# A change to a kernel

A Trainium2 kernel in Tile for eight cores. Each change is traced through the code before it is run; then its result is given, and at the end why.

## The inputs

From the reference program:

~~~python
kernel_name = 'mk_decoder_postln_d1_seqx_r4_8b5b1a'
~~~

The reference program's inputs, by name, type and shape, before any split over the cores:

~~~text
x: bfloat16 [16, 256, 256]
ctx_768: bfloat16 [16, 256, 192]
L0_attn_mu_k: bfloat16 [256]
L0_attn_mu_v: bfloat16 [256]
L0_attn_mu_r: bfloat16 [256]
L0_attn_Wk: bfloat16 [256, 256]
L0_attn_Wv: bfloat16 [256, 256]
L0_attn_Wr: bfloat16 [256, 256]
L0_attn_W_out: bfloat16 [256, 256]
L0_attn_w: bfloat16 [256]
L0_attn_u: bfloat16 [256]
L0_xattn_Wq: bfloat16 [256, 256]
L0_xattn_bq: bfloat16 [256]
L0_xattn_Wk: bfloat16 [192, 256]
L0_xattn_bk: bfloat16 [256]
L0_xattn_Wv: bfloat16 [192, 256]
L0_xattn_bv: bfloat16 [256]
L0_xattn_Wo: bfloat16 [256, 256]
L0_xattn_bo: bfloat16 [256]
L0_ffn_w_gate: bfloat16 [16, 256]
L0_ffn_w1_e: bfloat16 [16, 128, 256]
L0_ffn_w3_e: bfloat16 [16, 128, 256]
L0_ffn_w2_e: bfloat16 [16, 256, 128]
L0_ffn_w1_s: bfloat16 [256, 256]
L0_ffn_w3_s: bfloat16 [256, 256]
L0_ffn_w2_s: bfloat16 [256, 256]
~~~

## The kernel

This version passes the check below. Parts that the changes do not touch are left out, as marked.

~~~python
from contextlib import ExitStack
import concourse.bass as bass
import concourse.tile as tile
from concourse import mybir
from concourse.libnrt import PhysicalAddress, logical_to_physical_core_id
from concourse.masks import make_identity
BF = mybir.dt.bfloat16
F32 = mybir.dt.float32
ALU = mybir.AluOpType
ACTF = mybir.ActivationFunctionType
AX = mybir.AxisListType
CORES = ("core_a", "core_b", "hbm")
POOL, PE, ACT, DVE = (mybir.EngineType.Pool, mybir.EngineType.PE, mybir.EngineType.Activation, mybir.EngineType.DVE)
# ... lines 14 to 21 left out
def kernel(tc, ins, outs):
# ... lines 23 to 25 left out
    I = {k.replace("L0_", ""): v[tuple(slice(None) for _ in v.shape)] for k, v in ins.items()}
    with ExitStack() as es:
        con = es.enter_context(tc.sbuf_pool(name="con", bufs=1))
        wk = es.enter_context(tc.sbuf_pool(name="wk", bufs=2))
# ... lines 30 to 34 left out
        kM = con.tile([128, 2, 8, 512], BF, name="kM")
        vaug = con.tile([128, 4, 16, 17], BF, name="vaug")
        low = con.tile([128, 4, 4], F32, name="low")
        upp = con.tile([128, 4, 4], F32, name="upp")
        with tc.manual_schedule(engines={POOL}):
            for m, n in enumerate(("attn_mu_k", "attn_mu_v", "attn_mu_r", "attn_w", "attn_u")):
# ... lines 41 to 43 left out
                nc.gpsimd.dma_start(out=vec[m:m + 1, :], in_=I[n].unsqueeze(0))
            nc.gpsimd.memset(vaug[:, :, :, 16:17], 1.0)
            nc.gpsimd.memset(low[:], 0.0)
            nc.gpsimd.memset(upp[:], 0.0)
            for i in range(4):
                if i > 0:
                    nc.gpsimd.memset(low[:, i, 0:i], 1.0)
                if i < 3:
                    nc.gpsimd.memset(upp[:, i, i + 1:4], 1.0)
            nc.gpsimd.memset(kM[:].rearrange("p c h k -> p (c h k)").bitcast(F32), 0.0)
        wz = con.tile([128, 512], BF, name="wz")
        nc.vector.memset(wz[:], 0.0)
# ... lines 56 to 58 left out
        for m, n in enumerate(("attn_Wk", "attn_Wv", "attn_Wr", "attn_W_out")):
            (nc.scalar, nc.sync)[m % 2].dma_start(out=wa[:, m], in_=I[n].rearrange("(o p) d -> p o d", p=128))
        for m, n in enumerate(("xattn_bq", "xattn_bk", "xattn_bv")):
            nc.sync.dma_start(out=vec[5 + m:6 + m, :], in_=I[n].unsqueeze(0))
# ... lines 63 to 77 left out
            nc.sync.dma_start(out=we2[:, e], in_=I["ffn_w2_e"][e].rearrange("(o p) f -> p o f", p=128))
        for t, n in ((wqx, "xattn_Wq"), (wox, "xattn_Wo")):
            nc.sync.dma_start(out=t[:], in_=I[n].rearrange("(c p) d -> p c d", p=128))
        wg = con.tile([16, 256], BF, name="wg")
        nc.sync.dma_start(out=wg[:], in_=I["ffn_w_gate"][:, :])
        bo = con.tile([1, 256], BF, name="bo")
        nc.sync.dma_start(out=bo[:], in_=I["xattn_bo"].unsqueeze(0))
        wsh = con.tile([128, 3, 2, 256], BF, name="wsh")
        for m, n in enumerate(("ffn_w1_s", "ffn_w3_s", "ffn_w2_s")):
            nc.sync.dma_start(out=wsh[:, m], in_=I[n].rearrange("(o p) d -> p o d", p=128))
        mine = con.tile([128, 1536], BF, name="mine")
        wall = con.tile([128, 8, 1536], BF, name="wall")
        xs = con.tile([128, 2, 8, 2, 2, 16], BF, name="xs")
        xr = con.tile([128, 2, 8, 2, 2, 16], BF, name="xr")
        ysend = con.tile([128, 4, 256], BF, name="ysend")
        gat = con.tile([128, 4, 8, 256], BF, name="gat")
        xT = con.tile([128, 2, 32, 16], BF, name="xT")
        EK = con.tile([128, 2, 2, 2, 16, 17], BF, name="EK")
        nc.vector.memset(EK[:].rearrange("p h c k b t -> p (h c k b) t")[:, :, 0:1], 0.0)
        m01 = con.tile([128, 32, 17], BF, name="m01")
        nc.vector.memset(m01[:], 1.0)
        nc.vector.memset(m01[:, :, 0:1], 0.0)
        mhalf = con.tile([128, 1], F32, name="mhalf")
        nc.vector.memset(mhalf[:], -0.5)
        eb = con.tile([128, 16], F32, name="eb")
        nc.vector.memset(eb[:], 2.718281828459045)
        epsb = con.tile([128, 1], F32, name="epsb")
        nc.vector.memset(epsb[:], 1e-5)
        ones = con.tile([1, 128], BF, name="ones")
        nc.vector.memset(ones[:], 1.0)
        cc = es.enter_context(tc.collective(
            replica_groups=G, shared_outs=[wall[:], xr[:], gat[:]], sems=7))
        vT = con.tile([128, 2, 16], F32, name="vT")
        omu = con.tile([128, 2, 3], F32, name="omu")
        dec = con.tile([128, 2, 3], F32, name="dec")
        wT = con.tile([128, 3, 2, 256], BF, name="wT")
        w1 = con.tile([128, 3, 2, 256], BF, name="w1")
        w2 = con.tile([128, 3, 2, 256], BF, name="w2")
        wo = con.tile([128, 2, 256], BF, name="wo")
        amask = con.tile([128, 2, 544], F32, name="amask")
        S = con.tile([128, 2, 2, 544], F32, name="S")
        O = con.tile([128, 2, 2, 2, 256], BF, name="O")
        E = con.tile([128, 2, 512], F32, name="E")
        sgr = con.tile([128, 2, 512], BF, name="sgr")
        D = con.tile([128, 2, 512], F32, name="D")
        rd = con.tile([128, 2, 512], BF, name="rd")
        ns = con.tile([128, 2, 512], BF, name="ns")
        y = con.tile([128, 2, 2, 256], BF, name="y")
        ctxT = con.tile([128, 2, 512], BF, name="ctxT")
        wsT = con.tile([128, 3, 2, 256], BF, name="wsT")
        wgT = con.tile([128, 2, 16], BF, name="wgT")
        bvb = con.tile([128, 2], BF, name="bvb")
        bor = con.tile([1, 256], BF, name="bor")
        bqs = con.tile([128, 2], F32, name="bqs")
        kb = con.tile([128, 2, 512], BF, name="kb")
        def stat(p):
            mv = wk.tile([128, 2], F32, name="mv", tag="mv", bufs=6)
            st = wk.tile([128, 6], F32, name="st", tag="st", bufs=4)
            nc.vector.bn_stats(out=st[:], in_=p)
            nc.vector.bn_aggr(out=mv[:], in_=st[:])
            return mv
        def rstd(mv):
            rs = wk.tile([128, 1], F32, name="rs", tag="rs", bufs=6)
            nc.vector.tensor_scalar(out=rs[:], in0=mv[:, 1:2], scalar1=1e-5, scalar2=None, op0=ALU.add)
            nc.gpsimd.tensor_tensor(out=rs[:], in0=rs[:], in1=mhalf[:], op=ALU.pow)
            return rs
        def normalise(dst, p, mv, rs):
            nc.vector.tensor_scalar(out=dst, in0=p, scalar1=mv[:, 0:1], scalar2=rs[:], op0=ALU.subtract, op1=ALU.mult)
        es.enter_context(tc.manual_schedule(engines={PE}))
        with tc.psum_pool(name="psA", bufs=1) as ps, tc.manual_schedule(engines={ACT, DVE, POOL}):
            def trt(dt=BF):
                return ps.tile([128, 512 if dt == F32 else 1024], dt, name="tr", tag="tr", bufs=2)
            def mmt():
                return ps.tile([128, 512], F32, name="mm", tag="mm", bufs=6)
            p = mmt()
            for _ in range(10):
                nc.tensor.matmul(p[:], lhsT=wz[:, 0:128], rhs=wz[:], start=True, stop=True)
            for c in range(2):
                t = trt()
                for i in range(4):
# ... lines 158 to 174 stand in the diff
            for m in range(3):
                for d in range(2):
                    nc.vector.tensor_scalar(out=w1[:, m, d], in0=wT[:, m, d], scalar1=vT[:, d, m:m + 1], scalar2=None, op0=ALU.mult)
                    nc.vector.tensor_scalar(out=w2[:, m, d], in0=wT[:, m, d], scalar1=omu[:, d, m:m + 1], scalar2=None, op0=ALU.mult)
            for c in range(2):
                nc.vector.tensor_scalar(out=amask[:, c], in0=m01[:].rearrange("p b t -> p (b t)"), scalar1=dec[:, c, 1:2], scalar2=None, op0=ALU.mult)
            pkvr = [[], []]
            def proj(h):
                for m in range(3):
                    p = mmt()
                    pkvr[h].append(p)
                    for c in range(2):
                        pc = p[:, c * 256:(c + 1) * 256].rearrange("p (b t) -> p b t", t=16)
                        for d, w in ((0, w1), (0, w2), (1, w2), (1, w1)):
# ... lines 189 to 199 stand in the diff
                nc.vector.tensor_tensor(out=EK[:, h, c, 1, :, 1:17], in0=pkvr[h][1][:, c * 256:(c + 1) * 256].rearrange("p (b t) -> p b t", t=16),
                                        in1=EK[:, h, c, 0, :, 1:17], op=ALU.mult)
            def scan(h, c):
                nc.vector.tensor_tensor_scan(out=S[:, h, c], data0=amask[:, c], data1=EK[:, h, c].rearrange("p k b t -> p (k b t)"),
                                             initial=0.0, op0=ALU.mult, op1=ALU.add)
            def outs_(h, c):
# ... lines 206 to 217 stand in the diff
            def wout(h):
                for i in range(2):
                    p = mmt()
                    po[h].append(p)
                    q = p[:, 0:256]
                    for c in range(2):
                        nc.tensor.matmul(q, lhsT=y[:, h, c, i * 128:(i + 1) * 128], rhs=wo[:, c], start=c == 0, stop=False)
                    for c in range(2):
                        nc.tensor.matmul(q[:, c * 128:(c + 1) * 128], lhsT=xT[:, c, h * 16 + i * 8:h * 16 + i * 8 + 8].rearrange("p b t -> p (b t)"), rhs=ident[:], start=False, stop=c == 1)
            def ln1_stat(h):
                mv = wk.tile([128, 2, 2], F32, name="mv2", tag="mv2", bufs=2)
                rs = wk.tile([128, 2], F32, name="rs2", tag="rs2", bufs=2)
                sts = [wk.tile([128, 6], F32, name="st2", tag="st2", bufs=4) for _ in range(2)]
                for i in range(2):
                    nc.vector.bn_stats(out=sts[i][:], in_=po[h][i][:, 0:256])
                for i in range(2):
                    nc.vector.bn_aggr(out=mv[:, i], in_=sts[i][:])
                nc.scalar.activation(out=rs[:], in_=mv[:, :, 1], func=ACTF.Ln, bias=epsb[:])
                nc.scalar.activation(out=rs[:], in_=rs[:], func=ACTF.Exp, scale=-0.5)
                ln1[h] = (mv, rs)
            def ln1_norm(h):
                mv, rs = ln1[h]
                nb = wk.tile([128, 1], F32, name="nb", tag="nb", bufs=2)
                nc.vector.scalar_tensor_tensor(out=nb[:], in0=mv[:, 1, 0:1], scalar=-1.0, in1=rs[:, 1:2], op0=ALU.mult, op1=ALU.mult)
                nc.scalar.activation(out=x1[:, h, 1], in_=po[h][1][:, 0:256], func=ACTF.Identity, scale=rs[:, 1:2], bias=nb[:])
                nc.vector.tensor_scalar(out=x1[:, h, 0], in0=po[h][0][:, 0:256], scalar1=mv[:, 0, 0:1], scalar2=rs[:, 0:1], op0=ALU.subtract, op1=ALU.mult)
            def x1_send(h):
                ts = [trt(), trt()]
                for i in range(2):
                    for c in range(2):
                        nc.tensor.transpose(ts[i][:, c * 128:(c + 1) * 128], x1[:, h, i, c * 128:(c + 1) * 128], ident[:])
                for i in range(2):
                    eng = nc.scalar.copy if i else nc.vector.tensor_copy
                    eng(out=xs[:, h].rearrange("p s t c b -> p c (s t) b")[:, :, :, i * 8:(i + 1) * 8],
                        in_=ts[i][:, 0:256].rearrange("p (c b t) -> p c t b", c=2, t=16))
                cc.remote_dma_broadcast_einops(
                    xr[:, h].rearrange("p r t c b -> p r (t c b)"), xs[:, h].rearrange("p s t c b -> p s (t c b)"),
                    remote_sem=cc.sems[1 + h], rearrange="R p S f -> S p R f")
            def w_out_T():
                t = trt()
                for d in range(2):
                    for o in range(2):
                        nc.tensor.transpose(t[:, d * 256 + o * 128:d * 256 + (o + 1) * 128], wa[:, 3, o, d * 128:(d + 1) * 128], ident[:])
                nc.scalar.copy(out=wo[:].rearrange("p c d -> p (c d)"), in_=t[:, 0:512])
            def ctx_T():
                for n, w in ((0, 128), (1, 64)):
                    t = trt()
                    for k in range(4):
                        nc.tensor.transpose(t[0:w, k * 128:(k + 1) * 128], ctx[:, k, n * 128:n * 128 + w], ident[:])
                    nc.scalar.copy(out=ctxT[0:w, n], in_=t[0:w, 0:512])
            def k_proj():
                for c in range(2):
                    p = trt(F32)
                    nc.tensor.matmul(p[:], lhsT=wkx[:, 0, c * 128:(c + 1) * 128], rhs=ctxT[:, 0], start=True, stop=False)
# ... lines 272 to 278 stand in the diff
                    k = k2 * 2 + j
                    nc.tensor.matmul(p[:, j * 256:(j + 1) * 256], lhsT=ctxT[:, 0, k * 128:(k + 1) * 128], rhs=wvx[:, 0], start=True, stop=False)
                    nc.tensor.matmul(p[:, j * 256:(j + 1) * 256], lhsT=ctxT[0:64, 1, k * 128:(k + 1) * 128], rhs=wvx[0:64, 1], start=False, stop=True)
                nc.scalar.copy(out=vaug[:, k2 * 2:k2 * 2 + 2, :, 0:16].rearrange("p k h d -> p (k h) d"), in_=p[:].rearrange("p (h d) -> p h d", d=16))
            def experts_T(e):
                t = trt()
                for k in range(2):
                    nc.tensor.transpose(t[:, k * 128:(k + 1) * 128], we1[:, e, k * 128:(k + 1) * 128], ident[:])
                    nc.tensor.transpose(t[:, 256 + k * 128:256 + (k + 1) * 128], we3[:, e, k * 128:(k + 1) * 128], ident[:])
                    nc.tensor.transpose(t[:, 512 + k * 128:512 + (k + 1) * 128], we2[:, e, k], ident[:])
                nc.scalar.copy(out=mine[:, e * 768:(e + 1) * 768], in_=t[:, 0:768])
            def bias_row():
                nc.vector.tensor_copy(out=bvb[:], in_=vT[:, :, 7])
                nc.vector.tensor_scalar(out=bqs[:], in0=vT[:, :, 5], scalar1=0.25, scalar2=None, op0=ALU.mult)
                p = trt(F32)
                for c in range(2):
                    nc.tensor.matmul(p[0:1, 0:256], lhsT=bvb[:, c:c + 1], rhs=wox[:, c], start=c == 0, stop=c == 1)
                nc.vector.tensor_tensor(out=bor[:], in0=p[0:1, 0:256], in1=bo[:], op=ALU.add)
            def shared_T():
                for m in range(3):
                    t = trt()
                    for k in range(2):
                        for o in range(2):
                            nc.tensor.transpose(t[:, k * 256 + o * 128:k * 256 + (o + 1) * 128], wsh[:, m, o, k * 128:(k + 1) * 128], ident[:])
                    nc.scalar.copy(out=wsT[:, m].rearrange("p k f -> p (k f)"), in_=t[:, 0:512])
                t = trt()
                for c in range(2):
# ... lines 306 to 345 stand in the diff
        cc.wait_inc(cc.sems[1], 16, acquire=[xr[:, 0]])
        cc.wait_inc(cc.sems[2], 16, acquire=[xr[:, 1]])
        qT = con.tile([128, 2, 2, 256], BF, name="qT")
        on = con.tile([128, 4, 256], BF, name="on")
        oT = con.tile([128, 4, 2, 128], BF, name="oT")
        x2 = con.tile([128, 4, 256], BF, name="x2")
        x2T = con.tile([128, 4, 2, 128], BF, name="x2T")
        xcp = con.tile([128, 2, 2, 256], BF, name="xcp")
        rec = con.tile([128, 4, 16], F32, name="rec")
        wB = con.tile([128, 4, 16, 128], BF, name="wB")
        ez = con.tile([128, 4, 16], F32, name="ez")
        comb = con.tile([128, 4, 16], BF, name="comb")
        o_ = out.rearrange("(r t) (h p) d -> t h p r d", t=2, p=128)
        with tc.psum_pool(name="psX", bufs=1, reuse_waits="tile") as ps:
            def bank2():
                return ps.tile([128, 2, 512], F32, name="b2", tag="b2", bufs=2)
            def bank1():
                return ps.tile([128, 512], F32, name="b1", tag="b1", bufs=2)
            def misc(dt=F32):
                return ps.tile([128, 512 if dt == F32 else 1024], dt, name="misc", tag="misc", bufs=2)
            for b in range(2):
                pq = bank2()
                for c in range(2):
                    for k in range(2):
                        nc.tensor.matmul(pq[:, c, 0:256].rearrange("p (r h q) -> p r h q", r=8, h=2), lhsT=wqx[:, k, c * 128:(c + 1) * 128],
                                         rhs=xr[:, :, :, b, k, :].rearrange("p h r q -> p r h q"), start=k == 0, stop=k == 1)
                nc.vector.tensor_scalar(out=qT[:, 0, b], in0=pq[:, 0, 0:256], scalar1=0.25, scalar2=bqs[:, 0:1], op0=ALU.mult, op1=ALU.add)
                nc.scalar.activation(out=qT[:, 1, b], in_=pq[:, 1, 0:256], func=ACTF.Identity, scale=0.25, bias=bqs[:, 1:2])
            for b in range(2):
                for c in range(2):
                    nc.gpsimd.tensor_copy(out=xcp[:, b, c, :].rearrange("p (r h q) -> p r h q", r=8, h=2),
                                          in_=xr[:, :, :, b, c, :].rearrange("p h r q -> p r h q"))
            opt, ptt, accs = {}, {}, {}
            def scores(n):
                u, c, g = n // 4, n % 4 // 2, n % 2
                b, qt = u // 2, u % 2
                sc = bank2()
                for i in range(4):
                    for kt in range(2):
                        nc.tensor.matmul(sc[:, i // 2, (i % 2) * 256 + kt * 128:(i % 2) * 256 + (kt + 1) * 128],
                                         lhsT=kM[:, c, 4 * g + i, b * 256 + kt * 128:b * 256 + (kt + 1) * 128],
                                         rhs=qT[:, c, b, qt * 128:(qt + 1) * 128], start=True, stop=True)
                pt = wk.tile([128, 4, 2, 128], BF, name="pt", tag="pt", bufs=4)
                nc.scalar.activation(out=pt[:].rearrange("p i k q -> p (i k q)"), in_=sc[:].rearrange("p a q -> p (a q)"), func=ACTF.Exp)
                ptt[n] = pt
            def pv(n):
                u, c, g = n // 4, n % 4 // 2, n % 2
                if n % 4 == 0:
                    opt[u] = bank1()
                op = opt[u][:, 0:272].rearrange("p (h d) -> p h d", d=17)
                for i in range(4):
                    hh = c * 8 + 4 * g + i
                    for kt in range(2):
                        nc.tensor.matmul(op[:, hh, :], lhsT=ptt[n][:, i, kt, :], rhs=vaug[:, u // 2 * 2 + kt, hh, :], start=kt == 0, stop=kt == 1)
                if n % 4 == 3:
                    nc.vector.reciprocal(out=rec[:, u], in_=op[:, :, 16])
                    nc.vector.tensor_tensor(out=on[:, u].rearrange("p (h d) -> p h d", d=16), in0=op[:, :, 0:16],
                                            in1=rec[:, u].unsqueeze(2).to_broadcast([128, 16, 16]), op=ALU.mult)
            def post_a(u):
                t = misc(BF)
                for c in range(2):
                    nc.tensor.transpose(t[:, c * 128:(c + 1) * 128], on[:, u, c * 128:(c + 1) * 128], ident[:])
                nc.vector.tensor_copy(out=oT[:, u].rearrange("p c q -> p (c q)"), in_=t[:, 0:256])
            def post_b(u):
                b, qt = u // 2, u % 2
                p = misc()
                q = p[:, 0:256]
                for c in range(2):
                    nc.tensor.matmul(q, lhsT=oT[:, u, c], rhs=wox[:, c], start=c == 0, stop=False)
                for c in range(2):
                    nc.tensor.matmul(q[:, c * 128:(c + 1) * 128], lhsT=xcp[:, b, c, qt * 128:(qt + 1) * 128], rhs=ident[:], start=False, stop=False)
                nc.tensor.matmul(q, lhsT=ones[:], rhs=bor[:], start=False, stop=True)
                mv = stat(q)
                normalise(x2[:, u], q, mv, rstd(mv))
            def post_c(u):
                t = misc(BF)
# ... lines 422 to 470 stand in the diff
                nc.tensor.transpose(t[0:16, 0:128], comb[:, u], ident[:])
                cT = wk.tile([16, 128], BF, name="cT", tag="cT", bufs=2)
                nc.vector.tensor_copy(out=cT[:], in_=t[0:16, 0:128])
                cTs[u] = cT
                if u:
                    cD = nc.dram_tensor(f"cD{u}", [16, 128], BF)
                    nc.sync.dma_start(out=cD[:, :], in_=cT[:])
                    nc.sync.dma_start(out=wB[:, u], in_=cD[:, :].unsqueeze(0).to_broadcast([128, 16, 128]))
            def gate_c(u, q):
                p = misc()
                for i in range(4):
                    e = 4 * q + i
                    nc.tensor.matmul(p[:, i * 128:(i + 1) * 128], lhsT=ident[0:16, e:e + 1].to_broadcast([16, 128]), rhs=cTs[u][:], start=True, stop=True)
                nc.vector.tensor_copy(out=wB[:, u, 4 * q:4 * q + 4].rearrange("p e q -> p (e q)"), in_=p[:])
            hs = {}
            def up(u, q):
                n = 2 if q < 0 else 4
                gu = bank2()
                for m in range(2):
                    for i in range(n):
                        for k in range(2):
                            if q < 0:
                                l = wsT[:, m, k, i * 128:(i + 1) * 128]
                            else:
# ... lines 495 to 510 stand in the diff
                    nc.tensor.matmul(accs[u][:, 0:256], lhsT=ident[:], rhs=x2[:, u], start=True, stop=False)
# ... lines 512 to 520 stand in the diff
                    nc.sync.dma_start(out=o_[u // 2, u % 2], in_=gat[:, u])
# ... lines 522 to 533 stand in the diff
                if n > 0:
# ... lines 535 to 549 stand in the diff
~~~

## The check

Each version is built for the chip and then run in the instruction-level simulator with its race detector on. The run must end, and the outputs must be finite and agree with the reference within bounds. A version can fail by a data race, a semaphore race, a deadlock, NaN or inf, wrong values, a read of memory that it has not written, or a refusal by the build. The simulator fills memory that was never written with NaN and refuses most reads of bytes that still belong to an earlier tile. Tile gives a tile its slot at its first write; tiles of one tag take their slots in the order in which the code first writes them, while other ready work may be reordered; a deadlock over slots is found when the kernel is built. The race detector takes semaphore waits and drains, with what follows from them, as order. Queue order serves between TensorE's matmuls and transposes, except in the row-tile case below; on another engine it does not order a compute instruction's write after an earlier compute instruction's read, whatever the distance. It also counts as data races, when nothing orders them, two engines on one PSUM bank and 32-partition quadrant, reads included; two matmuls from different row tiles of one tiling mode into one bank and quadrant; and two Pool instructions in which different Q7 cores both read or both write the same 16 partitions, the cores being counted from each operand's start partition. A wait on an engine's compute instruction covers its earlier compute instructions. Most reads of SBUF or PSUM bytes last written under another tensor's name are refused, padding included.

## Change 1, to the kernel above

~~~diff
--- before.py
+++ after.py
@@ -158,17 +158,23 @@
                     nc.tensor.transpose(t[:, i * 128:(i + 1) * 128], xin[:, i, c * 128:(c + 1) * 128], ident[:])
                 eng = nc.vector.tensor_copy if c else nc.scalar.copy
                 eng(out=xT[:, c].rearrange("p (b i) t -> p i t b", i=4), in_=t[:, 0:512].rearrange("p (i t b) -> p i t b", i=4, t=16))
-            for m in range(3):
+            def w_T(m):
                 t = trt()
                 for d in range(2):
                     for o in range(2):
                         nc.tensor.transpose(t[:, d * 256 + o * 128:d * 256 + (o + 1) * 128], wa[:, m, o, d * 128:(d + 1) * 128], ident[:])
                 nc.scalar.copy(out=wT[:, m].rearrange("p d f -> p (d f)"), in_=t[:, 0:512])
+            w_T(0)
             t = trt()
             for c in range(2):
                 nc.tensor.transpose(t[:, c * 16:(c + 1) * 16], vec[:, c * 128:(c + 1) * 128], ident[0:16, 0:16])
             nc.vector.tensor_copy(out=vT[:], in_=t[:, 0:32].rearrange("p (c v) -> p c v", c=2))
             nc.vector.tensor_scalar(out=omu[:], in0=vT[:, :, 0:3], scalar1=-1.0, scalar2=1.0, op0=ALU.mult, op1=ALU.add)
+            w_T(1)
+            w_T(2)
+            p = mmt()
+            for _ in range(5):
+                nc.tensor.matmul(p[:], lhsT=wz[:, 0:128], rhs=wz[:], start=True, stop=True)
             nc.scalar.activation(out=dec[:, :, 0], in_=vT[:, :, 3], func=ACTF.Exp)
             nc.scalar.activation(out=dec[:, :, 1], in_=dec[:, :, 0], func=ACTF.Exp, scale=-1.0)
             nc.scalar.activation(out=dec[:, :, 2], in_=vT[:, :, 4], func=ACTF.Exp)
@@ -189,11 +195,11 @@
                             prev = w is w2
                             nc.tensor.matmul(pc[:, :, 1:16] if prev else pc, lhsT=w[:, m, d, c * 128:(c + 1) * 128],
                                              rhs=xT[:, d, h * 16:(h + 1) * 16, 0:15 if prev else 16], start=d == 0 and not prev, stop=d == 1 and not prev)
-            def exps(h):
-                pk, pv, pr = pkvr[h]
-                for c in range(2):
-                    nc.scalar.activation(out=EK[:, h, c, 0, :, 1:17], in_=pk[:, c * 256:(c + 1) * 256].rearrange("p (b t) -> p b t", t=16), func=ACTF.Exp)
-                nc.scalar.activation(out=E[:, h], in_=pr[:], func=ACTF.Exp, scale=-1.0)
+            def exp_k(h):
+                for c in range(2):
+                    nc.scalar.activation(out=EK[:, h, c, 0, :, 1:17], in_=pkvr[h][0][:, c * 256:(c + 1) * 256].rearrange("p (b t) -> p b t", t=16), func=ACTF.Exp)
+            def sig_r(h):
+                nc.scalar.activation(out=E[:, h], in_=pkvr[h][2][:], func=ACTF.Exp, scale=-1.0)
                 nc.scalar.activation(out=E[:, h], in_=E[:, h], func=ACTF.Ln, bias=1.0)
                 nc.scalar.activation(out=sgr[:, h], in_=E[:, h], func=ACTF.Exp, scale=-1.0)
             def ekv(h, c):
@@ -206,12 +212,14 @@
                 nc.vector.scalar_tensor_tensor(
                     out=O[:, h, c].rearrange("p k (b t) -> p (k b) t", t=16), in0=EK[:, h, c].rearrange("p k b t -> p (k b) t")[:, :, 1:17],
                     scalar=dec[:, c, 2:3], in1=S[:, h, c].rearrange("p (kb t) -> p kb t", t=17)[:, :, 0:16], op0=ALU.mult, op1=ALU.add)
-            def ratio(h):
-                nc.gpsimd.tensor_tensor(out=ns[:, h].rearrange("p (c f) -> p c f", c=2), in0=O[:, h, :, 1], in1=sgr[:, h].rearrange("p (c f) -> p c f", c=2), op=ALU.mult)
-                nc.scalar.activation(out=D[:, h].rearrange("p (c f) -> p c f", c=2), in_=O[:, h, :, 0], func=ACTF.Ln)
-                nc.scalar.activation(out=rd[:, h], in_=D[:, h], func=ACTF.Exp, scale=-1.0)
-            def yy(h):
-                nc.vector.tensor_tensor(out=y[:, h].rearrange("p c f -> p (c f)"), in0=ns[:, h], in1=rd[:, h], op=ALU.mult)
+            def ratio(h, c):
+                f = slice(c * 256, (c + 1) * 256)
+                nc.gpsimd.tensor_tensor(out=ns[:, h, f], in0=O[:, h, c, 1], in1=sgr[:, h, f], op=ALU.mult)
+                nc.scalar.activation(out=D[:, h, f], in_=O[:, h, c, 0], func=ACTF.Ln)
+                nc.scalar.activation(out=rd[:, h, f], in_=D[:, h, f], func=ACTF.Exp, scale=-1.0)
+            def yy(h, c):
+                f = slice(c * 256, (c + 1) * 256)
+                nc.vector.tensor_tensor(out=y[:, h, c], in0=ns[:, h, f], in1=rd[:, h, f], op=ALU.mult)
             po = [[], []]
             ln1 = [[], []]
             x1 = con.tile([128, 2, 2, 256], BF, name="x1")
@@ -272,7 +280,7 @@
                     nc.tensor.matmul(p[:], lhsT=wkx[0:64, 1, c * 128:(c + 1) * 128], rhs=ctxT[0:64, 1], start=False, stop=True)
                     nc.scalar.activation(out=kb[:, c], in_=p[:], func=ACTF.Identity, bias=vT[:, c, 6:7])
                 for hh in range(8):
-                    nc.sync.dma_start(out=kM[16 * hh:16 * hh + 16, :, hh, :], in_=kb[16 * hh:16 * hh + 16])
+                    (nc.sync, nc.gpsimd)[hh % 2].dma_start(out=kM[16 * hh:16 * hh + 16, :, hh, :], in_=kb[16 * hh:16 * hh + 16])
             def v_proj(k2):
                 p = trt(F32)
                 for j in range(2):
@@ -306,40 +314,46 @@
                     nc.tensor.transpose(t[:, c * 16:(c + 1) * 16], wg[:, c * 128:(c + 1) * 128], ident[0:16, 0:16])
                 nc.scalar.copy(out=wgT[:].rearrange("p c e -> p (c e)"), in_=t[:, 0:32])
             proj(0)
-            exps(0)
+            exp_k(0)
             ekv(0, 0)
             proj(1)
             scan(0, 0)
+            sig_r(0)
             ekv(0, 1)
             outs_(0, 0)
             scan(0, 1)
+            exp_k(1)
+            ratio(0, 0)
+            outs_(0, 1)
+            ekv(1, 0)
+            ratio(0, 1)
+            sig_r(1)
             w_out_T()
             ctx_T()
-            outs_(0, 1)
-            exps(1)
-            ratio(0)
+            scan(1, 0)
+            ekv(1, 1)
+            yy(0, 0)
+            yy(0, 1)
+            outs_(1, 0)
+            wout(0)
+            scan(1, 1)
             k_proj()
-            ekv(1, 0)
-            scan(1, 0)
+            ln1_stat(0)
+            ratio(1, 0)
+            outs_(1, 1)
+            ln1_norm(0)
+            ratio(1, 1)
+            x1_send(0)
+            yy(1, 0)
+            yy(1, 1)
             v_proj(0)
             v_proj(1)
-            yy(0)
-            wout(0)
-            outs_(1, 0)
-            ekv(1, 1)
-            ln1_stat(0)
-            scan(1, 1)
-            ln1_norm(0)
-            x1_send(0)
-            outs_(1, 1)
-            ratio(1)
+            wout(1)
+            ln1_stat(1)
+            bias_row()
+            ln1_norm(1)
             experts_T(0)
             experts_T(1)
-            yy(1)
-            wout(1)
-            ln1_stat(1)
-            ln1_norm(1)
-            bias_row()
             x1_send(1)
             cc.remote_dma_broadcast_einops(wall[:], mine[:], remote_sem=cc.sems[0], repeat="R p f -> S p R f")
             shared_T()
@@ -422,49 +436,46 @@
                 for c in range(2):
                     nc.tensor.transpose(t[:, c * 128:(c + 1) * 128], x2[:, u, c * 128:(c + 1) * 128], ident[:])
                 nc.vector.tensor_copy(out=x2T[:, u].rearrange("p c q -> p (c q)"), in_=t[:, 0:256])
-            def gate_a(u):
+            def gate_z(u):
                 z = misc()
                 for c in range(2):
                     nc.tensor.matmul(z[:, 0:16], lhsT=x2T[:, u, c], rhs=wgT[:, c], start=c == 0, stop=c == 1)
-                if u < 3:
+                if u < 2:
                     nc.scalar.activation(out=ez[:, u], in_=z[:, 0:16], func=ACTF.Exp, scale=-1.0)
                 else:
                     nc.vector.tensor_scalar(out=ez[:, u], in0=z[:, 0:16], scalar1=-1.0, scalar2=None, op0=ALU.mult)
                     nc.gpsimd.tensor_tensor(out=ez[:, u], in0=eb[:], in1=ez[:, u], op=ALU.pow)
+            def gate_a(u):
                 def tmp(shape, name):
                     return wk.tile(shape, F32, name=name, tag=name, bufs=3)
-                s = tmp([128, 16], "s")
-                nc.vector.tensor_scalar(out=ez[:, u], in0=ez[:, u], scalar1=1.0, scalar2=None, op0=ALU.add)
-                nc.vector.reciprocal(out=s[:], in_=ez[:, u])
+                V = nc.vector
+                s, hi, lo, h3, gs = tmp([128, 16], "s"), tmp([128, 4, 2], "hi"), tmp([128, 4, 2], "lo"), tmp([128, 4, 3], "h3"), tmp([128, 4], "gs")
+                df, bt, rank, msd, rp = tmp([128, 4, 4], "df"), tmp([128, 4, 8], "bt"), tmp([128, 4], "rank"), tmp([128, 20], "msd"), tmp([128, 20], "rp")
+                top, ws, sel = tmp([128, 8], "top"), tmp([128, 1], "ws"), tmp([128, 16], "sel")
                 s4 = s[:].rearrange("p (g e) -> p g e", e=4)
-                hi, lo = tmp([128, 4, 2], "hi"), tmp([128, 4, 2], "lo")
-                nc.vector.tensor_tensor(out=hi[:], in0=s4[:, :, 0:2], in1=s4[:, :, 2:4], op=ALU.max)
-                nc.vector.tensor_tensor(out=lo[:], in0=s4[:, :, 0:2], in1=s4[:, :, 2:4], op=ALU.min)
-                h3 = tmp([128, 4, 3], "h3")
-                nc.vector.tensor_tensor(out=h3[:, :, 0:2], in0=hi[:], in1=lo[:], op=ALU.add)
-                nc.vector.tensor_tensor(out=h3[:, :, 2], in0=hi[:, :, 0], in1=hi[:, :, 1], op=ALU.add)
-                gs = tmp([128, 4], "gs")
-                nc.vector.tensor_reduce(out=gs[:], in_=h3[:], axis=AX.X, op=ALU.max)
-                df = tmp([128, 4, 4], "df")
-                nc.vector.tensor_tensor(out=df[:], in0=gs[:].unsqueeze(1).to_broadcast([128, 4, 4]), in1=gs[:].unsqueeze(2).to_broadcast([128, 4, 4]), op=ALU.subtract)
-                bt = tmp([128, 4, 8], "bt")
-                nc.vector.scalar_tensor_tensor(out=bt[:, :, 0:4], in0=df[:], scalar=0.0, in1=low[:], op0=ALU.is_ge, op1=ALU.mult)
-                nc.vector.scalar_tensor_tensor(out=bt[:, :, 4:8], in0=df[:], scalar=0.0, in1=upp[:], op0=ALU.is_gt, op1=ALU.mult)
-                rank = tmp([128, 4], "rank")
-                nc.vector.tensor_reduce(out=rank[:], in_=bt[:], axis=AX.X, op=ALU.add)
-                msd, rp, top = tmp([128, 20], "msd"), tmp([128, 20], "rp"), tmp([128, 8], "top")
-                nc.vector.memset(msd[:, 16:20], 2.0)
-                nc.vector.scalar_tensor_tensor(out=msd[:, 0:16].rearrange("p (g e) -> p g e", e=4), in0=rank[:].unsqueeze(2).to_broadcast([128, 4, 4]),
-                                               scalar=1.5, in1=s4, op0=ALU.is_lt, op1=ALU.mult)
-                nc.vector.max(out=top[:], in_=msd[:])
-                nc.vector.match_replace(out=rp[:], in_to_replace=top[:], in_values=msd[:], imm_value=-1.0)
-                ws = tmp([128, 1], "ws")
-                nc.vector.tensor_reduce(out=ws[:], in_=top[:, 4:8], axis=AX.X, op=ALU.add)
-                nc.vector.tensor_scalar(out=ws[:], in0=ws[:], scalar1=1e-6, scalar2=None, op0=ALU.add)
-                nc.vector.reciprocal(out=ws[:], in_=ws[:])
-                sel = tmp([128, 16], "sel")
-                nc.vector.scalar_tensor_tensor(out=sel[:], in0=rp[:, 0:16], scalar=0.0, in1=s[:], op0=ALU.is_lt, op1=ALU.mult)
-                nc.vector.tensor_scalar(out=comb[:, u], in0=sel[:], scalar1=ws[:], scalar2=None, op0=ALU.mult)
+                return [
+                    lambda: V.memset(msd[:, 16:20], 2.0),
+                    lambda: V.tensor_scalar(out=ez[:, u], in0=ez[:, u], scalar1=1.0, scalar2=None, op0=ALU.add),
+                    lambda: V.reciprocal(out=s[:], in_=ez[:, u]),
+                    lambda: V.tensor_tensor(out=hi[:], in0=s4[:, :, 0:2], in1=s4[:, :, 2:4], op=ALU.max),
+                    lambda: V.tensor_tensor(out=lo[:], in0=s4[:, :, 0:2], in1=s4[:, :, 2:4], op=ALU.min),
+                    lambda: V.tensor_tensor(out=h3[:, :, 2], in0=hi[:, :, 0], in1=hi[:, :, 1], op=ALU.add),
+                    lambda: V.tensor_tensor(out=h3[:, :, 0:2], in0=hi[:], in1=lo[:], op=ALU.add),
+                    lambda: V.tensor_reduce(out=gs[:], in_=h3[:], axis=AX.X, op=ALU.max),
+                    lambda: V.tensor_tensor(out=df[:], in0=gs[:].unsqueeze(1).to_broadcast([128, 4, 4]), in1=gs[:].unsqueeze(2).to_broadcast([128, 4, 4]), op=ALU.subtract),
+                    lambda: V.scalar_tensor_tensor(out=bt[:, :, 0:4], in0=df[:], scalar=0.0, in1=low[:], op0=ALU.is_ge, op1=ALU.mult),
+                    lambda: V.scalar_tensor_tensor(out=bt[:, :, 4:8], in0=df[:], scalar=0.0, in1=upp[:], op0=ALU.is_gt, op1=ALU.mult),
+                    lambda: V.tensor_reduce(out=rank[:], in_=bt[:], axis=AX.X, op=ALU.add),
+                    lambda: V.scalar_tensor_tensor(out=msd[:, 0:16].rearrange("p (g e) -> p g e", e=4), in0=rank[:].unsqueeze(2).to_broadcast([128, 4, 4]),
+                                                   scalar=1.5, in1=s4, op0=ALU.is_lt, op1=ALU.mult),
+                    lambda: V.max(out=top[:], in_=msd[:]),
+                    lambda: V.tensor_reduce(out=ws[:], in_=top[:, 4:8], axis=AX.X, op=ALU.add),
+                    lambda: V.match_replace(out=rp[:], in_to_replace=top[:], in_values=msd[:], imm_value=-1.0),
+                    lambda: V.tensor_scalar(out=ws[:], in0=ws[:], scalar1=1e-6, scalar2=None, op0=ALU.add),
+                    lambda: V.scalar_tensor_tensor(out=sel[:], in0=rp[:, 0:16], scalar=0.0, in1=s[:], op0=ALU.is_lt, op1=ALU.mult),
+                    lambda: V.reciprocal(out=ws[:], in_=ws[:]),
+                    lambda: V.tensor_scalar(out=comb[:, u], in0=sel[:], scalar1=ws[:], scalar2=None, op0=ALU.mult),
+                ]
             cTs = {}
             def gate_b(u):
                 t = misc(BF)
@@ -495,16 +506,20 @@
                                 r, o = 2 * q + i // 2, i % 2 * 768 + m * 256 + k * 128
                                 l = wall[:, r, o:o + 128]
                             nc.tensor.matmul(gu[:, m, i * 128:(i + 1) * 128], lhsT=l, rhs=x2T[:, u, k], start=k == 0, stop=k == 1)
-                w = n * 128
+                return gu
+            def act(u, q, gu):
+                w = 256 if q < 0 else 512
                 sg = wk.tile([128, 512], BF, name="sg", tag="sg", bufs=3)
                 nc.scalar.activation(out=sg[:, 0:w], in_=gu[:, 0, 0:w], func=ACTF.Silu)
-                if q >= 0:
-                    sw = wk.tile([128, 512], BF, name="sw", tag="sw", bufs=3)
-                    nc.vector.tensor_tensor(out=sw[:], in0=sg[:], in1=wB[:, u, 4 * q:4 * q + 4].rearrange("p e q -> p (e q)"), op=ALU.mult)
-                    sg = sw
                 h = wk.tile([128, 512], BF, name="h", tag="h", bufs=3)
-                nc.vector.tensor_tensor(out=h[:, 0:w], in0=gu[:, 1, 0:w], in1=sg[:, 0:w], op=ALU.mult)
                 hs[u, q] = h
+                if q < 0:
+                    nc.vector.tensor_tensor(out=h[:, 0:w], in0=gu[:, 1, 0:w], in1=sg[:, 0:w], op=ALU.mult)
+                    return
+                uw = wk.tile([128, 512], BF, name="uw", tag="uw", bufs=3)
+                nc.vector.tensor_tensor(out=uw[:], in0=gu[:, 1], in1=wB[:, u, 4 * q:4 * q + 4].rearrange("p e q -> p (e q)"), op=ALU.mult)
+                pop(2)
+                nc.vector.tensor_tensor(out=h[:], in0=uw[:], in1=sg[:], op=ALU.mult)
             def down(u, q):
                 if q < 0:
                     accs[u] = bank1()
@@ -512,9 +527,7 @@
                 for i in range(2 if q < 0 else 4):
                     w2t = wsT[:, 2, i] if q < 0 else wall[:, 2 * q + i // 2, i % 2 * 768 + 512:i % 2 * 768 + 768]
                     nc.tensor.matmul(accs[u][:, 0:256], lhsT=hs[u, q][:, i * 128:(i + 1) * 128], rhs=w2t, start=False, stop=q == 3 and i == 3)
-            def finish(u):
-                mv = stat(accs[u][:, 0:256])
-                normalise(ysend[:, u], accs[u][:, 0:256], mv, rstd(mv))
+            def send(u):
                 cc.remote_dma_broadcast_einops(gat[:, u], ysend[:, u], remote_sem=cc.sems[3 + u], repeat="R p f -> S p R f")
                 cc.wait_inc(cc.sems[3 + u], 16, acquire=[gat[:, u]])
                 if u < 3:
@@ -522,12 +535,26 @@
                 else:
                     for j in range(2):
                         (nc.sync, nc.scalar)[j].dma_start(out=o_[u // 2, u % 2, :, j * 4:(j + 1) * 4], in_=gat[:, u, j * 4:(j + 1) * 4])
-            side = {}
-            for u in range(4):
-                for f, at in ((post_a, (5, 9, 13, 17)), (post_b, (6, 10, 14, 18)), (post_c, (9, 13, 17, 20)), (gate_a, (10, 14, 18, 21)), (gate_b, (15, 18, 20, 24))):
-                    side.setdefault(at[u], []).append((f, u))
-            main = [("s", n) for n in range(16)]
-            ffn = [(u, q) for u in range(4) for q in range(-1, 4)]
+            def finish(u):
+                v = {}
+                def a():
+                    v["mv"] = stat(accs[u][:, 0:256])
+                    v["rs"] = rstd(v["mv"])
+                def b():
+                    normalise(ysend[:, u], accs[u][:, 0:256], v["mv"], v["rs"])
+                    send(u)
+                return [a, lambda: None, lambda: None, lambda: None, b] if u < 3 else [a, b]
+            queue = []
+            def pop(k):
+                for _ in range(k):
+                    if queue:
+                        queue.pop(0)()
+            side, side2 = {}, {}
+            for f, at in ((post_a, (5, 9, 13)), (post_b, (6, 10, 14)), (post_c, (9, 13)), (gate_z, (10, 14))):
+                for u, n in enumerate(at):
+                    side.setdefault(n, []).append((f, u))
+            for n, f, u in ((0, post_c, 2), (0, post_a, 3), (1, gate_z, 2), (1, post_b, 3), (2, gate_b, 1), (4, post_c, 3), (5, gate_z, 3), (8, gate_b, 2), (13, gate_b, 3)):
+                side2.setdefault(n, []).append((f, u))
             for n in range(17):
                 if n < 16:
                     scores(n)
@@ -535,15 +562,27 @@
                     pv(n - 1)
                 for f, u in side.get(n, []):
                     f(u)
+                    if f is gate_z:
+                        for g in gate_a(u):
+                            g()
+                if n == 15:
+                    gate_b(0)
             for q in range(4):
                 gate_c(0, q)
             cc.wait_inc(cc.sems[0], 16, acquire=[wall[:]])
-            for n in range(len(ffn) + 1):
-                if n < len(ffn):
-                    up(*ffn[n])
-                if n > 0:
-                    down(*ffn[n - 1])
-                    if ffn[n - 1][1] == 3:
-                        finish(ffn[n - 1][0])
-                for f, u in side.get(17 + n, []):
-                    f(u)
+            ffn = [(0, -1), (1, -1)] + [(u, q) for u in range(2) for q in range(4)]
+            ffn += [(2, -1), (3, -1)] + [(u, q) for u in range(2, 4) for q in range(4)]
+            with tc.manual_schedule(engines={DVE}):
+                for n in range(len(ffn) + 1):
+                    if n < len(ffn):
+                        gu = up(*ffn[n])
+                        act(*ffn[n], gu)
+                    if n > 0:
+                        down(*ffn[n - 1])
+                        if ffn[n - 1][1] == 3:
+                            queue[0:0] = finish(ffn[n - 1][0])
+                    for f, u in side2.get(n, []):
+                        f(u)
+                    if n in (3, 8):
+                        queue += gate_a(2 if n == 3 else 3)
+                    pop(3 if n < len(ffn) else 9)
~~~

### Trace

1. Hunks in order.
 - a: `w_T(m)` replaces the loop; a second warm-up `p = mmt()` with 5 matmuls (tag "mm", bufs 6).
 - b: `exps` splits into `exp_k` and `sig_r`.
 - c: `ratio` and `yy` go per c, over 256-column slices of `ns`, `D`, `rd`, `y`.
 - d: half the `kM` DMAs move to `nc.gpsimd`.
 - e: the attention phase is reordered.
 - f: `gate_a` splits into `gate_z` and a list of lambdas over tags "s", "hi", ... (bufs 3).
 - g: `up` returns `gu`; `act` makes `uw` and `h`, with `pop(2)` between them.
 - h: `finish` returns a list; `send` is split off.
 - i: `queue`, `side`, `side2`, a new `ffn` order, and DVE manual in the FFN.

2. Hunk a: does the extra "mm" tile starve the six slots? First writes: warm-up 1 in slot 0, warm-up 2 in slot 1, proj(0) in slots 2-4, proj(1) in slots 5, 0, 1. Both warm-up tiles have only TensorE accessors, earlier on the same queue. `wout(0)` can then take the slots of proj(0)'s k and v, last read by `exp_k(0)` and `ekv(0, 1)`, both coded earlier. `wout(1)` can take those of proj(0)'s r (read by `sig_r(0)`) and proj(1)'s k (read by `exp_k(1)` and not later). No cycle.

3. Hunks b, c, e: does each moved read follow its write? `ratio(0, 0)` reads `sgr[:, 0]` from `sig_r(0)` and `O[:, 0, 0]` from `outs_(0, 0)`; both precede it. `ratio(0, 1)` follows `outs_(0, 1)`, which follows `scan(0, 1)`. For h=1, `sig_r(1)` and `outs_(1, 0)` precede `ratio(1, 0)`, and `outs_(1, 1)` precedes `ratio(1, 1)`. `yy(1, 0)` and `yy(1, 1)` fill both halves before `wout(1)`. `w_out_T()` writes `wo` before `wout(0)`. The GpSimd operands `O`, `sgr`, `ns` are SBUF tiles, so the rule that this engine has no PSUM access is kept.

4. Hunk d: `kM[16 * hh:16 * hh + 16, :, hh, :]` is disjoint per hh. The memset of `kM` is an earlier Pool instruction on the same tile, and Tile generates the wait for each DMA from either queue. No cast: `kb` and `kM` are both BF. Legal.

5. Hunk i, before the FFN: `gate_z(0)` at n=10 and `gate_z(1)` at n=14 run all their `gate_a` lambdas at once, so `comb[:, 0]` and `comb[:, 1]` are written before `gate_b(0)` at n=15 and `gate_b(1)` at FFN n=2. `cTs[0]` precedes `gate_c(0, q)`. These reads are covered.

6. FFN order: indices 0,1 are (0,-1),(1,-1); 2-5 are (0,0..3); 6-9 are (1,0..3); 10,11 are (2,-1),(3,-1); 12-15 are (2,0..3); 16-19 are (3,0..3). Inside a trip: `up`, `act` (which pops 2 only if q >= 0, since q < 0 returns earlier), `down`, insertion of `finish` at the front, `side2`, `queue += gate_a`, `pop(3)`. Is each `comb[:, u]` popped before its `gate_b(u)`? The `gate_a` list has 20 entries: the memset, `ez`, the reciprocal, hi, lo, two h3, gs, df, two bt, rank, msd, max, the ws reduce, match_replace, the ws add, sel, the ws reciprocal, comb. The write of `comb[:, u]` is entry 20.

7. Queue for u=2, by remaining entries. n=3: 20 added, pop 3, 17. n=4: 15, 12. n=5: 10, 7. n=6: 5; `down(0, 3)` puts five `finish(0)` entries in front, 10; pop 3, 7. n=7: the two popped are a no-op and `b`, leaving 5; pop 3, 2. n=8: `act(1, 2)` pops the last two, 0. `gate_b(2)` then runs with `comb[:, 2]` written. It closes with nothing to spare.

8. Queue for u=3. n=8: 20 added, pop 3, 17. n=9: `act(1, 3)` to 15, then 12. n=10: (2,-1) pops nothing in `act`; `down(1, 3)` adds five for `finish(1)`, 17; pop 3, 14, which are a no-op, `b` and 12 gate entries. n=11: (3,-1) pops nothing in `act`; pop 3 takes the no-op, `b` and one gate entry, 11. n=12: `act(2, 0)` to 9, then 6. n=13: `act(2, 1)` to 4. Then `side2` at 13 runs `gate_b(3)`.

9. The four left are the ws add, sel, the ws reciprocal, and `tensor_scalar(out=comb[:, u], ...)`. So at n=13 `nc.tensor.transpose(t[0:16, 0:128], comb[:, u], ident[:])` with u=3 is traced before any write of `comb[:, 3]`. Could something else have written it? `comb = con.tile([128, 4, 16], BF, name="comb")` has no memset after it, and the other writes go to slices 0, 1 and 2. The u=3 write comes in the closing `pop(3)` of n=13 and the pops of n=14, after the transpose. Tile derives dependencies from the traced order, so it makes that write wait for the read, not the reverse. The transpose therefore reads 16 columns that were never written, on every schedule. The values would then go through `cT` and `cD3` into `wB[:, 3]` and the outputs of u=3.

10. Could an earlier build fault come first? "b1": accs[2] is first written by `down(2, -1)` at n=11 and needs accs[0] free, whose last read is `finish(0)`'s `b` at n=7. accs[3] at n=12 needs accs[1], freed by `b` at n=11. "b2": `up(n)` needs `act(n-2)`, coded earlier. "uw" and "h" have 3 slots and are consumed within a trip or the next. The gate temporaries of u=3 reuse those of u=0, finished long before. No slot cycle appears. `uw` reads one PSUM operand, and the second product has both inputs in SBUF, so the limit of one PSUM tensor input on VectorE is kept.

11. Semaphores: `cc.sems[3 + u]` gets one broadcast and one `wait_inc` per u, from `send`. `finish(2)` enters at n=16 and `finish(3)` at n=20, where `pop(9)` drains what remains. No new sharing.

12. Weighing: the early read of `comb[:, 3]` is certain by count, while every other place closes. The forecast is a read of never-written memory at `gate_b(3)`; the NaN it would spread is the consequence of that read.

Verdict before the run: it reads memory that it has not written, or goes out of bounds (chance of passing: 4 in 100).

### Result

The version produced NaN or inf.

~~~text
concourse.bass_interp.WorkerFailure: Worker process crashed during simulation: 1 (exit code 1), 2 (exit code 1), 3 (exit code 1), 4 (exit code 1), 5 (exit code 1), 6 (exit code 1), 7 (exit code 1), 8 (exit code 1)
Worker 1 raised bass_rust.NonfiniteError: misc_1523 has 2048 nan elements, 100%
(The other workers' errors are in this exception's `raised`, and on stderr.)
~~~

## Trying a fix

Step 9 found this fault. The 2048 NaN elements of `misc_1523` are 16 x 128, the output `t[0:16, 0:128]` of the transpose in `gate_b(3)`, coded at n=13 with four entries, the write of `comb[:, 3]` last, still queued. The repair must place `gate_b(3)` after that write.

~~~diff
--- before.py
+++ after.py
@@ -554,5 +554,5 @@
                 for u, n in enumerate(at):
                     side.setdefault(n, []).append((f, u))
-            for n, f, u in ((0, post_c, 2), (0, post_a, 3), (1, gate_z, 2), (1, post_b, 3), (2, gate_b, 1), (4, post_c, 3), (5, gate_z, 3), (8, gate_b, 2), (13, gate_b, 3)):
+            for n, f, u in ((0, post_c, 2), (0, post_a, 3), (1, gate_z, 2), (1, post_b, 3), (2, gate_b, 1), (4, post_c, 3), (5, gate_z, 3), (8, gate_b, 2), (14, gate_b, 3)):
                 side2.setdefault(n, []).append((f, u))
             for n in range(17):
~~~

At n=13 the closing `pop(3)` leaves one entry, and `act(2, 2)` at n=14 pops it before `side2` runs, so `comb[:, 3]` is written first. `wB[:, 3]` is first read by `act(3, 0)` at n=16, still later in the code. The "misc" and "cT" slots were last used at n=8 or earlier. The remaining risk is a fault after this point that the NaN hid, such as one in the last sends; none shows by count. Chance of passing: 88 in 100.

The patched version passed the check.

The pass confirms that `comb[:, 3]` was the missing write and that no later fault was hidden behind it; the patched version was not run on a chip. The patch cures the fault and keeps every hunk. It gives up one trip of lead between `gate_b(3)` and the read of `wB[:, 3]` at n=16. Both `(8, gate_b, 2)` and `(14, gate_b, 3)` still rest on pop counts: the first has no slack, as `act(1, 2)` pops the last two entries, and the second has one entry of slack, as `act(2, 2)` may pop two and finds one. Calling `gate_b(u)` once the last entry is popped would remove that.

## Why change 1 failed

Tile takes dependencies from the order of the trace, so a write traced after a read waits for that read and cannot supply it. Before the change `gate_a(u)` emitted its instructions at once, and `gate_b(u)` was placed at a later index for every u, so the write of `comb[:, u]` always came first.

On a chip the run is harmed too: the stale bytes become weights in `wB[:, 3]`, which multiply the routed experts' terms in the outputs of u=3 (not run).

The trace in hindsight. The trace reached the true cause. Steps 7 and 8 decided it, and recounting gives the same numbers: 20 entries, empty for u=2 at n=8, 4 left for u=3 at n=13.

One detail of step 9 is false: "The u=3 write comes in the closing `pop(3)` of n=13 and the pops of n=14". That `pop(3)` takes the other three of the four entries; the write of `comb[:, 3]` is the last one, popped by `act(2, 2)` at n=14.

The verdict named the read of unwritten memory, while the simulator reported the NaN that step 12 called its consequence, at the transpose output itself. The patched version keeps the rest of the change and passed, so the check finds no fault in the build or the attention phase. The count did not rest on left-out lines.

To carry over. Where a change defers instructions into a queue that is popped in fixed portions, count the entries left at each trip, including work inserted in front and trips that pop less, and compare this with the fixed trip at which a consumer of the last entry is traced.
